# A change to a kernel

A Trainium2 kernel in raw Bass. Each change is traced through the code before it is run; then its result is given, and at the end why.

## The inputs

From the reference program:

~~~python
kernel_name = 'mk_gnn_resnorm_d2_gnn_r8_d2e7c8'
~~~

The reference program's inputs, by name, type and shape:

~~~text
x: float32 [6250, 64]
src: int32 [206250]
dst: int32 [206250]
edge_attr_64: float32 [206250, 64]
L0_gnn_W_l1: float32 [64, 128]
L0_gnn_b_l1: float32 [128]
L0_gnn_W_r1: float32 [64, 128]
L0_gnn_W_l2: float32 [128, 128]
L0_gnn_b_l2: float32 [128]
L0_gnn_W_r2: float32 [128, 128]
L0_gnn_W_out: float32 [128, 64]
L0_gnn_b_out: float32 [64]
L1_gnn_u: float32 [256, 64]
L1_gnn_W1a: float32 [128, 64]
L1_gnn_b1a: float32 [64]
L1_gnn_W1b: float32 [64, 64]
L1_gnn_b1b: float32 [64]
L1_gnn_W2a: float32 [192, 64]
L1_gnn_b2a: float32 [64]
L1_gnn_W2b: float32 [64, 64]
L1_gnn_b2b: float32 [64]
~~~

## The kernel

This version passes the check below. Parts that the changes do not touch are left out, as marked.

~~~python
from contextlib import ExitStack
import math
import concourse.bass as bass
from concourse import mybir
F32 = mybir.dt.float32
BF16 = mybir.dt.bfloat16
FP16 = mybir.dt.float16
I32 = mybir.dt.int32
I16 = mybir.dt.int16
ALU = mybir.AluOpType
ACT = mybir.ActivationFunctionType
AX_X = mybir.AxisListType.X
P = 128
N = 6250
E = 206250
F = 64
# ... lines 17 to 21 left out
SRC_BLOCKS = -(-N // P)
# ... lines 23 to 36 left out
SB_GROUPS = 56
# ... lines 38 to 46 left out
SETS = 2
# ... lines 48 to 51 left out
EG = 1024
EJ = EG // P
# ... lines 54 to 57 left out
DEEP = 6
RG = 5
NR = 8
# ... lines 61 to 64 left out
PWIN = 192
UT = 4
PRING = 4
BEFORE = 3 * (NSB - 1) + 3 - PG
UNIT_RING = 3
# ... lines 70 to 79 left out
def cell_runs(tiles):
    cuts = [0] + [b for b in range(1, NCELL) if tiles[b] != tiles[b - 1]] + [NCELL]
    runs = list(zip(cuts, cuts[1:]))
    return runs + [(NCELL, NCELL + 1)]
CELL_TILES = [cell_tiles(r) for r in range(NR)]
TILE_CELL = [b for tiles in CELL_TILES for b, n in enumerate(tiles) for _ in range(n)]
NTILES = len(TILE_CELL)
# ... lines 87 to 120 left out
assert sum(len(k) for k in SLOT_STEPS) == STEPS and sum(len(u) for u in UNIT_LOADS) == UNITS
assert FIN_ROOT + 5 < NEGC and step_slot(STEPS - 1) < LAST_STEP
assert SETS * CH == SBW and SB_GROUPS % SLOTS == SLOTS // 2
def build(nc, x, src, dst, edge_attr, Wl1, bl1, Wr1, Wl2, bl2, Wr2, Wout, bout,
          u, W1a, b1a, W1b, b1b, W2a, b2a, W2b, b2b, out):
    def dram(name, shape, dt):
        return nc.dram_tensor(name, shape, dt, kind="Internal").ap()
# ... lines 128 to 135 left out
    sorted_d = dram("sorted_edges", [NTILES * P + PRING * EG, F + 2], F32)
    with ExitStack() as ctx:
        def sb(name, shape, dt):
            return ctx.enter_context(nc.sbuf_tensor(name, shape, dt))
# ... lines 140 to 145 left out
        ar1 = sb("arena1", [P, 3 * SRC_BLOCKS * H // 2 + 2 * NCH * H + NCH * F], F32)
# ... lines 147 to 183 left out
        ident = sb("ident", [P, P], F32)
# ... lines 185 to 197 left out
        flag_i = sb("flag_i", [1, 2], I32)
# ... lines 199 to 206 left out
        Wedge = sb("Wedge", [P, 2 * F], F32)
# ... lines 208 to 218 left out
        base_i = sb("base_i", [1, NEG], I32)
# ... lines 220 to 225 left out
        src_i = over(0, EPP, I32)
        dst_i = over(4 * EPP, EPP, I32)
        lane_i = over(8 * EPP, EPP, I32)
        blk_i = over(12 * EPP, EPP, I32)
        grp_i = over(16 * EPP, EPP, I32)
        comb_rows = over(2 * SRC_BLOCKS * SBN, (RPP + HALO) * 2 * ROW, F32).rearrange("p (r c) -> p r c", c=2 * ROW)
# ... lines 232 to 234 left out
        x_rows = over(36 * EPP, SRC_BLOCKS * F, F32)
        x_rest = over(36 * EPP + 4 * SRC_BLOCKS * F, SRC_BLOCKS * F, F32)
        featT = over(0, NPAD, F32)
        sumT = over(4 * NPAD, NPAD, F32)
        ends = over(8 * NPAD, 2 * GE, I32).rearrange("p (a e) -> p a e", a=2)
        at = [0]
        at1 = [(DEEP - 2) * EJ * F]
        def edge_buf1(n, parts=P):
            w = ar1[0:parts, at1[0]:at1[0] + n]
            at1[0] += n
            return w
        def edge_buf(n, parts=P):
            w = A_raw[0:parts, 2 * at[0]:2 * (at[0] + n)].bitcast(F32)
            at[0] += n
            return w
        acc = edge_buf(N + PWIN, F + 1)
        gath = [edge_buf(EJ * F) for _ in range(DEEP)]
        attrT = [edge_buf(EJ * F) for _ in range(RING)]
        zs, ex, rl = ([edge_buf(EJ * F) for _ in range(2)] for _ in range(3))
        msg = [edge_buf(EJ * (F + 1)).rearrange("p (j f) -> p j f", j=EJ) for _ in range(RING)]
        hot = [edge_buf(EJ * WIN).rearrange("p (j n) -> p j n", j=EJ) for _ in range(RING)]
        attr = [edge_buf(EJ * F) for _ in range(2)]
        attr += [ar1[:, i * EJ * F:(i + 1) * EJ * F] for i in range(DEEP - 2)]
# ... lines 258 to 272 stand in the diff
        assert at1[0] <= 3 * SRC_BLOCKS * H // 2 + 2 * NCH * H + NCH * F
        in_window = zs[0].bitcast(mybir.dt.uint8)[:, 0:NEG * EJ]
        cnt_ps = [bank(f"cnt_ps{i}", [P, 512]) for i in range(2)]
        firsts_diag, ones_f = aggS[:, 0, 0:P], aggS[:, 1, 0:CH]
        coarse = cnt_ps[0][0:CH, 0:P]
        f16 = over(36 * EPP + 8 * SRC_BLOCKS * F, TROWS // P, I32).bitcast(I16)[:, 0:TROWS // P]
        hw = 3 * SRC_BLOCKS * H // 2
        pm_row = sb("pm_row", [P, PRING, EJ, F + 2], F32)
        hot_p.append(pm_row[:, :, :, :].rearrange("p k j f -> p (k j f)")[:, 0:UT * PWIN].rearrange("p (j n) -> p j n", j=UT))
        pm_ends = sb("pm_ends", [P, PRING, 2, EJ], I32)
        pm_cell = sb("pm_cell", [P, EJ], I32)
        pm_hot, pm_scan, pm_keep = (sb(n, [P, NCELL, EJ], FP16) for n in ("pm_hot", "pm_scan", "pm_keep"))
        pm_slot = sb("pm_slot", [P, NCELL, EJ], F32)
        pm_fits = sb("pm_fits", [P, NCELL, EJ], FP16)
# ... lines 287 to 299 stand in the diff
        h1m = [ar1[0:CH, hw + i * NCH * H:hw + (i + 1) * NCH * H].rearrange("p (c f) -> p c f", f=H) for i in range(2)]
        g2S = aggS[:, 0, :]
        h2T = aggS[:, 1, :]
        x2T = agg3S[0:F, 0, :]
# ... lines 304 to 311 left out
        src_cur = [sb(f"src_cur{i}", [P, EJ], I32) for i in range(DEEP)]
# ... lines 313 to 325 left out
        u_ps = bank("u_ps", [P, 512])
        v_ps = bank("v_ps", [P, 512])
        t_ps = bank("t_ps", [P, 512])
        t2_ps = bank("t2_ps", [P, 512])
        pads_set = sem("pads_set")
# ... lines 331 to 336 left out
        dve0 = sem("dve0")
# ... lines 338 to 387 left out
        pm_rows, PM_ROWS = x1_made, 3
        pm_blank, PM_BLANK = lane_moved, 1
        pm_const, PM_CONST = parts_found, 2
# ... lines 391 to 395 left out
        unit_in, UNIT_IN = [rows_ready, win_turned, rel_ready], [NSB, NSB + 1, (SETS + 1) * NSB + 1]
# ... lines 397 to 399 left out
        unit_turned, UNIT_TURNED = win_moved, 2 * NSB + 2
        unit_moved, UNIT_MOVED = hot_ready, NSB * SB_GROUPS
        lanes_spread, LANES_SPREAD = h_relu, NSB
        lanes_hot, LANES_HOT = win_dve, 2 * SETS * NSB
        unit_z, UNIT_Z = h_split, NSB
# ... lines 405 to 440 left out
        def _(sp):
# ... lines 442 to 466 left out
            for half in range(2):
                sp.dma_start(Wedge[half * F:(half + 1) * F, half * F:(half + 1) * F], W1a[F:2 * F, :]).then_inc(w2_in, 16)
# ... lines 469 to 482 left out
            def blank(r):
                n, top = sum(CELL_TILES[r]), sum(sum(t) for t in CELL_TILES[:r])
                sp.dma_start(sorted_d[top * P:(top + n) * P, :].rearrange("(p t) f -> p (t f)", p=P).rearrange("p (t f) -> p t f", f=2 * (F + 2)),
                             zrow[:, 0:4 * (F + 2)].bitcast(F32).unsqueeze(1).to_broadcast([P, n // 2, 2 * (F + 2)])).then_inc(pm_blank, 16)
# ... lines 487 to 595 left out
            def load_attr(h):
                g, k = PG + h, h % DEEP
                if h >= DEEP:
                    sp.wait_ge(attr_turned, h - DEEP + 1)
                if g < gE:
                    sp.dma_start(attr[k], edge_attr[g * EG:(g + 1) * EG, :].rearrange("(p j) f -> p (j f)", p=P)).then_inc(attr_in[k], 16)
                    return
# ... lines 603 to 613 stand in the diff
            sp.wait_ge(x2_kept, NSB)
            sp.wait_ge(p_stored, 16 * NSB)
            sp.dma_start(p_rows, p_d[0:SRC_BLOCKS * P, :].rearrange("(b p) f -> p b f", p=P)).then_inc(p_back, 16)
            for k in range(PRING):
# ... lines 618 to 659 left out
        def _(pool):
            pool.memset(dst_i, NO_NODE).then_inc(pads_set, 1)
            pool.memset(src_i, 0).then_inc(pads_set, 1)
            pool.memset(x_rows[:, whole * F:SRC_BLOCKS * F], 0.0).then_inc(pads_set, 1)
            pool.memset(Wedge[:, :], 0.0).then_inc(pads_set, 1)
            pool.memset(halo, 0.0).then_inc(pads_set, 1)
            pool.iota(iota_i[:, :], [[1, 512]], 0, 0).then_inc(iota_set, 1)
            pool.memset(ident[:, :], 0.0).then_inc(iota_set, 1)
# ... lines 668 to 672 left out
            pool.affine_select(out=ident[:, :], in_=ident[:, :], compare_op=ALU.not_equal, fill=1.0,
                               base=0, pattern=[[-1, P]], channel_multiplier=1).then_inc(iota_set, 1)
            pool.affine_select(out=cnt_sel[:, :], in_=cnt_sel[:, :], compare_op=ALU.not_equal, fill=1.0,
                               base=-F, pattern=[[0, 1]], channel_multiplier=1).then_inc(iota_set, 1)
# ... lines 677 to 728 left out
            pool.wait_ge(wide_out, 16)
            gather_windows(1)
            pool.wait_ge(first_in, 16 * WROWS)
            gather_fine(SOME, NSETS, fine_rest)
# ... lines 733 to 745 stand in the diff
                top = sum(sum(t) for t in CELL_TILES[:r])
                for b, e in cell_runs(tiles):
                    pool.iota(pm_first[:, r, b:e], [[(tiles + [1])[b], e - b]], top + sum(tiles[:b]), 0,
                              allow_small_or_imprecise_dtypes=True).then_inc(pm_const, 1)
# ... lines 750 to 766 left out
            for q in range(PG):
                k = q % PRING
                pool.wait_ge(pm_rows, PM_ROWS + q + 1)
                for j in range(EJ):
                    pool.indirect_dma_start(
                        out=sorted_d, out_offset=bass.IndirectOffsetOnAxis(ap=pm_to[:, k, j:j + 1], axis=0),
# ... lines 773 to 798 left out
            for k in range(DEEP):
                pool.wait_ge(idx_made, k + 1)
                gather(k, k)
                if k == 0:
                    pool.iota(iota_p, [[1, PWIN]], 1, 0, allow_small_or_imprecise_dtypes=True).then_inc(unit_set, 1)
# ... lines 804 to 829 left out
        def _(act):
# ... lines 831 to 838 left out
            act.activation(iota_code[:, :, :], iota_i[:, 0:P].unsqueeze(2).to_broadcast([P, P, 2]), ACT.Copy, bias=1.0).then_inc(consts, 1)
            act.activation(iota_w[:, :], iota_i[:, 0:WIN], ACT.Copy).then_inc(consts, 1)
            act.wait_ge(lane_made, 1)
            act.activation(comb[:, :, 0:ROW], lane_i.rearrange("p (r c) -> p r c", c=ROW), ACT.Copy).then_inc(lane_moved, 1)
            act.wait_ge(x_in, 32)
            act.activation(X12[:, :, 0:F], xr3, ACT.Copy).then_inc(x1_made, 1)
            act.wait_ge(lane_made, 2)
            act.activation(X12[:, :, F:2 * F], x_rest.rearrange("p (b f) -> p b f", f=F), ACT.Copy).then_inc(x1_made, 1)
            act.wait_ge(lane_made, 3)
            act.activation(X3[:, :, 0:F], x_rest.rearrange("p (b f) -> p b f", f=F), ACT.Copy).then_inc(x1_made, 1)
            def move_first(i):
                act.wait_ge(win_turned, i + 1)
                act.activation(laneT[:, i * CH:(i + 1) * CH], t2_ps[:, i * CH:(i + 1) * CH], ACT.Copy).then_inc(win_moved, 1)
                act.activation(codeT[:, i * CH:(i + 1) * CH], t2_ps[:, SBW + i * CH:SBW + (i + 1) * CH], ACT.Relu).then_inc(win_moved, 1)
            def move_windows(m):
                act.wait_ge(win_turned, m + 2)
                act.sem_inc(act_at, 1)
                act.activation(laneT[:, bass.ds(m * SBW, SBW)], t2_ps[:, 0:SBW], ACT.Copy).then_inc(win_moved, 1)
                act.activation(codeT[:, bass.ds(m * SBW, SBW)], t2_ps[:, SBW:2 * SBW], ACT.Relu).then_inc(win_moved, 1)
            def move_xT(m):
                act.wait_ge(xT_ready, m + 1)
                act.activation(xTs[0:F, :], t_ps[0:F, 0:SBN], ACT.Copy).then_inc(xT_moved, 1)
# ... lines 861 to 866 left out
            def move_agg(s, half):
                act.wait_ge(agg_ready, s + 1)
                act.activation(aggS[:, half, :], agg_ps[:, 0:SBN], ACT.Copy).then_inc(agg_moved, 1)
                act.activation(agg3S[:, half, :], agg3_ps[0:F + 1, 0:SBN], ACT.Copy).then_inc(agg_moved, 1)
            def move_group(s, half, b, k):
                act.wait_ge(groups_summed, (s * BODIES + b) * BG + (k + 1 + SLOTS))
                act.sem_inc(act_at, 1)
                act.activation(Asb(half)[:, :, bass.ds((b * BG + k) * GROUP, GROUP)].rearrange("p b (w j) -> p b w j", j=PAIR),
                               cnt_ps[k % 2][:, 0:SUB * CODES].rearrange("p (w b j) -> p b w j", w=SUB, j=PAIR),
                               ACT.Copy).then_inc(counts_moved, 1)
# ... lines 877 to 917 left out
            act.activation(WbT[:, 0:F], t_ps[0:F, 0:F], ACT.Copy, scale=SCALE).then_inc(wt_moved, 1)
# ... lines 919 to 927 left out
            def layer2(m, s=None, at=None):
                if not isinstance(m, int) or m < NSB - 1:
                    act.wait_ge(hT_turned, m + 1)
                    act.activation(hTs[:, :], t_ps[:, 0:SBN], ACT.Copy).then_inc(hT_moved, 1)
# ... lines 932 to 934 left out
                act.activation(h2T, t2_ps[:, 0:SBN], ACT.Copy).then_inc(h2_moved, 1)
# ... lines 936 to 940 left out
                act.activation(x2T, cnt_ps[1][0:F, 0:SBN], ACT.Copy).then_inc(x2_moved, 1)
                act.activation(x2all[:, bass.ds(at, 1), :, :].rearrange("p a c f -> p (a c) f"), x2c[:, :, :], ACT.Copy).then_inc(x2_kept, 1)
                if s == NSB - 1:
                    act.wait_ge(hT_turned, NSB)
                    act.activation(hTs[:, :], t2_ps[:, 0:SBN], ACT.Copy).then_inc(hT_moved, 1)
# ... lines 946 to 948 left out
            def move_agg2(s):
                act.wait_ge(agg2_ready, s + 1)
                act.activation(g2S, agg_ps[:, 0:SBN], ACT.Copy).then_inc(agg2_moved, 1)
# ... lines 952 to 959 left out
            with act.If_ne(act.to_reg(left), 0):
                general_begins(act)
                act.wait_ge(sums_done, 1)
                with act.Fori(0, NSB) as m:
                    act.wait_ge(h_ready, m + NSB)
                    act.sem_inc(act_at, 1)
                    act.activation(agg3S[:, 0, :], sumT[0:F + 1, bass.ds(m * SBN, SBN)], ACT.Copy).then_inc(agg_moved, 2)
                    move_xT(m + NSB)
                act.wait_ge(sums_done, 2)
                with act.Fori(0, NSB) as m:
                    act.wait_ge(u2_ready, m + NSB)
                    act.sem_inc(act_at, 1)
                    act.activation(g2S, sumT[:, bass.ds(m * SBN, SBN)], ACT.Copy).then_inc(agg2_moved, 1)
                    layer2(m + NSB, None, m)
                general_ends(act)
            def indices(h):
                act.activation(src_cur[h % DEEP][:, :], src_e[:, PG + h, :], ACT.Copy).then_inc(idx_made, 1)
            def move_attr(h):
# ... lines 978 to 980 left out
                act.activation(attrT[h % RING], t_ps[:, 0:EJ * F], ACT.Copy).then_inc(attr_moved, 1)
# ... lines 982 to 986 left out
                act.wait_ge(selu_act, 2 * h + 1)
                act.activation(ex[h % 2], rl[h % 2], ACT.Exp, bias=ln_alpha[:, 0:1], scale=-1.0).then_inc(selu_act, 1)
            def split_p(part):
                act.wait_ge(p_split, P_SPLIT + 2 * part) if part else act.wait_ge(p_back, P_BACK + 16)
# ... lines 991 to 1002 stand in the diff
                    act.wait_ge(unit_msg, UNIT_MSG + u - 1)
                act.activation(rl_p[u % 2], u_ps[:, 0:UT * F], ACT.Relu, scale=-1.0).then_inc(unit_selu, 1)
                act.wait_ge(unit_selu, UNIT_SELU + 2 * u + 1)
                act.activation(ex_p[u % 2], rl_p[u % 2], ACT.Exp, bias=ln_alpha[:, 0:1], scale=-1.0).then_inc(unit_selu, 1)
# ... lines 1007 to 1012 left out
            def fin_move(n):
# ... lines 1014 to 1016 left out
                act.activation(msgT4[n % 2][0:F, :], t2_ps[0:F, 0:SBN], ACT.Copy).then_inc(msg4_moved, 1)
# ... lines 1018 to 1027 left out
            act.activation(acc[:, :], zrow[0:F + 1, 0:1].to_broadcast([F + 1, N + PWIN]), ACT.Copy).then_inc(acc_zero, 1)
# ... lines 1029 to 1060 left out
            with act.If_ne(act.to_reg(left), 0):
                edges_end(act)
                with act.Fori(0, NEG) as g:
                    act.wait_ge(ge_added, g + 1)
                    act.sem_inc(act_at, 1)
                    act.activation(src_cur[0][:, :], src_e[:, bass.ds(g, 1), :].rearrange("p a j -> p (a j)"), ACT.Copy).then_inc(ge_idx, 1)
                    act.wait_ge(ge_turned, g + 1)
                    act.activation(attrT[0], t_ps[:, 0:EJ * F], ACT.Copy).then_inc(ge_moved, 1)
# ... lines 1069 to 1075 left out
        def _(pe):
# ... lines 1077 to 1079 left out
            def turn_first(i):
# ... lines 1081 to 1084 left out
                pe.transpose(t2_ps[:, SBW + i * CH:SBW + (i + 1) * CH], rel[:, 1, i, :], ident[0:CH, 0:CH]).then_inc(win_turned, 1)
# ... lines 1086 to 1192 left out
            pe.matmul(t2_ps[0:1, 0:1], chk[0:CH, 0:1], ones_c[0:CH, :], start=True, stop=True, skip_group_check=True).then_inc(chk_sum, 1)
            pe.transpose(t_ps[0:F, 0:F], W1bs[:, :], ident[0:F, 0:F])
            pe.matmul(v_ps[0:F, 0:1], W1bs[:, :], shift_b[:, 0:1], start=True, stop=True, skip_group_check=True).then_inc(wt_turned, 1)
# ... lines 1196 to 1201 left out
            pe.matmul(t2_ps[0:F + 1, 2 * F:3 * F], WbT[:, :], W2am[:, :], start=True, stop=True, skip_group_check=True).then_inc(wts_ready, 1)
            pe.wait_ge(wts_made, 5)
            def place_group(q):
# ... lines 1205 to 1207 left out
                pe.matmul(t_ps[:, SBN:SBN + NCELL], ones16[:, :], pm_seen[:, i % 2, :], start=False, stop=True, skip_group_check=True).then_inc(pm_off, 1)
# ... lines 1209 to 1258 left out
            def layer2(m, b, half, arrived=None):
                chunks = [slice(c * CH, (c + 1) * CH) for c in range(NCH)]
                if b == 0:
                    pe.wait_ge(gl_in, arrived) if arrived is not None else pe.wait_ge(hx_in[half], (m - half) * 16 + 32 + 16 * half)
                    if arrived is None:
                        pe.wait_ge(pm_rows, PM_ROWS + 3 * m + 3 - BEFORE)
# ... lines 1265 to 1268 left out
                    for c in range(NCH):
                        ins = pe.matmul(u_ps[0:CH, c * H:(c + 1) * H], g2S[:, chunks[c]], Wl2s[:, :], start=True, stop=True)
                    ins.then_inc(u2_ready, 1)
                if b == 1:
                    pe.wait_ge(hT_moved, m + 1)
                    for c in range(NCH):
                        ins = pe.matmul(v_ps[0:CH, c * H:(c + 1) * H], hTs[:, chunks[c]], Wr2s[:, :], start=True, stop=True)
                    ins.then_inc(v2_ready, 1)
                if b == 2:
                    pe.wait_ge(h2_ready, m + 1)
                    for c in range(NCH):
                        ins = pe.transpose(t2_ps[:, chunks[c]], hs[:, c, :], ident[0:CH, 0:CH])
# ... lines 1281 to 1286 left out
                if b == 5:
                    pe.wait_ge(x2_ready, m + 3)
                    pe.sem_inc(pe_at, 1)
                    for c in range(NCH):
                        ins = pe.transpose(cnt_ps[1][0:F, chunks[c]], x2c[:, c, :], ident[0:CH, 0:CH])
# ... lines 1292 to 1314 left out
            pe.matmul(t2_ps[:, 0:NEG], ones_r[:, :], base_f, start=True, stop=True).then_inc(bases_ready, 1)
            pe.matmul(t2_ps[:, 256:256 + NR * NCELL], ones16[:, :], pm_total[:, :, :], start=True, stop=True, skip_group_check=True).then_inc(bases_ready, 1)
            pe.wait_ge(chkB_made, 3)
            pe.matmul(t2_ps[0:1, 0:1], chk[:, 7:8], ones_c[:, :], start=True, stop=True).then_inc(chkB_sum, 1)
            def turn_attr(h):
# ... lines 1320 to 1323 left out
                for c in range(EJ // 2):
                    ins = pe.transpose(t_ps[:, c * P:(c + 1) * P], attr[k][:, c * P:(c + 1) * P], ident[:, :])
                ins.then_inc(attr_turned, 1)
            def attr_product(h):
# ... lines 1328 to 1330 left out
                for c in range(EJ // 2):
                    ins = pe.matmul(cnt_ps[h % 2][:, c * P:(c + 1) * P], attrT[h % RING][:, c * P:(c + 1) * P], Wedge[:, :], start=True, stop=True)
                ins.then_inc(z_ready, 1)
            def window_sums(h):
                pe.wait_ge(msg_made, h + 1)
                if h >= 1:
                    pe.wait_ge(acc_added, CONV_ADDS[h - 1])
                for j in range(EJ):
                    ins = pe.matmul(agg3_ps[0:F + 1, 0:WIN], msg[h % RING][:, j, :], hot[h % RING][:, j, :], start=(j == 0), stop=(j == EJ - 1))
# ... lines 1340 to 1366 stand in the diff
                            ins = pe.matmul(u_ps[:, j * F:(j + 1) * F], lane_p[u % 2][:, a, j * P:(j + 1) * P], P3[:, 2 * b + a, part, :],
                                            start=False, stop=(part == 2), skip_group_check=True)
                ins.then_inc(unit_z, 1)
            def unit_sums(u):
# ... lines 1371 to 1374 left out
                for j in range(UT):
                    ins = pe.matmul(agg_ps[0:F + 1, 0:PWIN], msg_p[u % 2][:, j, :], hot_p[u % 2][:, j, :],
                                    start=(j == 0), stop=(j == UT - 1), skip_group_check=True)
                ins.then_inc(unit_summed, 1)
            def fin_sums(n):
# ... lines 1380 to 1384 left out
                for c in range(NCH):
                    ins = pe.matmul(u_ps[0:CH, c * F:(c + 1) * F], acc[:, m * SBN + c * CH:m * SBN + (c + 1) * CH], Wc[:, :], start=True, stop=True)
                ins.then_inc(m_ready, 1)
            def fin_turn(n):
                pe.wait_ge(unit_moved, UNIT_MOVED + UNITS)
# ... lines 1390 to 1392 left out
                for c in range(NCH):
                    ins = pe.transpose(t2_ps[0:F, c * CH:(c + 1) * CH], msg4[n % 2][:, c, :], ident[0:CH, 0:CH])
                ins.then_inc(msg4_turned, 1)
            def fin_product(n):
# ... lines 1397 to 1400 left out
                for c in range(NCH):
                    ins = pe.matmul(v_ps[0:CH, c * F:(c + 1) * F], msgT4[n % 2][:, c * CH:(c + 1) * CH], W2bs[:, :], start=True, stop=True)
# ... lines 1403 to 1461 left out
        def _(dve):
            n0 = [0]
            def step(ins):
                n0[0] += 1
                ins.then_inc(dve0, 1)
                dve.wait_ge(dve0, n0[0])
# ... lines 1468 to 1472 left out
            dve.tensor_tensor(firsts_diag, ident[:, :], dst_i[:, 0:1].to_broadcast([P, P]), ALU.mult).then_inc(firsts_made, 1)
# ... lines 1474 to 1485 left out
            dve.tensor_scalar(lane_i, src_i, P - 1, None, ALU.bitwise_and).then_inc(lane_made, 1)
            dve.tensor_scalar(blk_i, src_i, 7, None, ALU.arith_shift_right).then_inc(dve0, 1)
# ... lines 1488 to 1492 left out
            def find_windows(m):
# ... lines 1494 to 1504 left out
                if first:
                    for i in range(SETS):
                        dve.tensor_scalar(rows[:, i, :], iota_w[0:CH, 0:WROWS], start[:, i:i + 1], None, ALU.add).then_inc(dve0, 1)
                    n0[0] += SETS
                    dve.wait_ge(dve0, n0[0])
# ... lines 1510 to 1564 left out
            def layer(m, at=None):
# ... lines 1566 to 1577 left out
                if general:
                    dve.wait_ge(h_stored, m * 64)
                    dve.tensor_tensor(hv[:, :, :], ht[:, :, :], grid(v_ps, H), ALU.add).then_inc(relu_made, 1)
                    dve.wait_ge(relu_made, at + 1)
                    dve.tensor_scalar(hs[:, :, :], hv[:, :, :], 0.0, None, ALU.max).then_inc(h_ready, 1)
                else:
                    if not isinstance(m, int) or m > 0:
                        dve.wait_ge(h_relu, m)
                    dve.tensor_tensor(hv[:, :, :], ht[:, :, :], grid(v_ps, H), ALU.add).then_inc(h_ready, 1)
            dve.wait_ge(consts, 2)
            step(dve.memset(zero_c[:, :], 0.0))
            step(dve.tensor_scalar(code0[:, :], code0[:, :], float(CODES), -1.0, ALU.mult, ALU.add))
# ... lines 1590 to 1620 left out
            dve.tensor_scalar(flag_i[0:1, 0:1], t2_ps[0:1, 0:1], float(E), None, ALU.not_equal).then_inc(flags, 1)
            dve.wait_ge(w2_in, 16 * 18)
            dve.tensor_scalar(u0b[:, :], shift_b[:, :], 0.0, u0[:, 0:1], ALU.mult, ALU.add).then_inc(wts_made, 1)
            dve.wait_ge(wt_turned, 1)
            dve.tensor_tensor(WbT[:, F:F + 1], v_ps[0:F, 0:1], b1bcol[:, :], ALU.add).then_inc(wts_made, 1)
            dve.wait_ge(wts_ready, 1)
            dve.tensor_tensor(c2[:, :], t2_ps[0:CH, 0:F], b2as[:, :], ALU.add).then_inc(wts_made, 1)
            dve.tensor_copy(Wc[:, :], t2_ps[0:F + 1, 2 * F:3 * F]).then_inc(wts_made, 1)
            dve.tensor_scalar(W2bs[0:F, :], W2bs[0:F, :], SCALE, None, ALU.mult)
            dve.tensor_tensor(W2bs[F:F + 1, :], t2_ps[F:F + 1, F:2 * F], b2bs[F:F + 1, :], ALU.add).then_inc(wts_made, 1)
            def normalise(link, to, var, std, m):
                link(dve.tensor_reduce(st[:, 0, :], yv[:, :, :], AX_X, ALU.add))
                link(dve.tensor_scalar(st[:, 1, :], st[:, 0, :], -1.0 / F, None, ALU.mult))
                link(dve.tensor_tensor(yd[:, :, :], yv[:, :, :], wide(st[:, 1, :], F), ALU.add))
                link(dve.tensor_tensor(yv[:, :, :], yd[:, :, :], yd[:, :, :], ALU.mult))
# ... lines 1636 to 1638 left out
            def sort_group(q):
# ... lines 1640 to 1642 left out
                step(dve.tensor_scalar(pm_cell[:, :], of, 8, None, ALU.arith_shift_right))
                dve.scalar_tensor_tensor(pm_row[:, k, :, F], pm_cell[:, :], -float(CELL), of, ALU.mult, ALU.add)
                dve.tensor_scalar(pm_row[:, k, :, F + 1], to, pm_below[:, r:r + 1], None, ALU.subtract)
                step(dve.tensor_tensor(pm_hot[:, :, :], iota_w[:, 0:NCELL].unsqueeze(2).to_broadcast([P, NCELL, EJ]),
                                       pm_cell[:, :].unsqueeze(1).to_broadcast([P, NCELL, EJ]), ALU.is_equal))
                dve.tensor_tensor_scan(pm_scan[:, :, :].rearrange("p b j -> p (b j)"), pm_keep[:, :, :].rearrange("p b j -> p (b j)"),
                                       pm_hot[:, :, :].rearrange("p b j -> p (b j)"), 0.0, ALU.mult, ALU.add).then_inc(pm_scanned, 1)
            def slot_group(q):
                r, i, k = q // RG, q % RG, q % PRING
                dve.wait_ge(pm_off, PM_OFF + q + 1)
                step(dve.tensor_tensor(pm_slot[:, :, :], pm_scan[:, :, :], t_ps[:, SBN:SBN + NCELL].unsqueeze(2).to_broadcast([P, NCELL, EJ]), ALU.add))
                step(dve.scalar_tensor_tensor(pm_fits[:, :, :], pm_slot[:, :, :], 1.0 / P, pm_first[:, r, 1:NCELL + 1].unsqueeze(2).to_broadcast([P, NCELL, EJ]),
                                              ALU.mult, ALU.is_le))
                step(dve.tensor_tensor(pm_fits[:, :, :], pm_fits[:, :, :], pm_hot[:, :, :], ALU.mult))
# ... lines 1657 to 1663 stand in the diff
                    step(dve.tensor_copy(pm_seen[:, 0, :], pm_first[:, r + 1, 0:NCELL]))
            def layer2(m, half, at=None, s=None):
                i = [0]
                at = m if at is None else at
# ... lines 1668 to 1672 left out
                if last:
                    dve.wait_ge(v2_ready, m + 1)
                    link(dve.tensor_tensor(hv[:, :, :], grid(v_ps, H), every(bl2s[:, :], H), ALU.add))
                link(dve.tensor_tensor(inv_c[:, :], inv[:, bass.ds(at, 1), :].rearrange("p a c -> p (a c)"), zero_c[:, :], ALU.add))
                dve.wait_ge(u2_ready, m + 1)
                link(dve.tensor_tensor(ht[:, :, :], grid(u_ps, H), wide(inv_c[:, :], H), ALU.mult))
                if not last:
                    dve.wait_ge(v2_ready, m + 1)
                    link(dve.tensor_tensor(hv[:, :, :], grid(v_ps, H), every(bl2s[:, :], H), ALU.add))
# ... lines 1682 to 1694 left out
                dve.tensor_tensor(x2c[:, :, :], yd[:, :, :], wide(st[:, 0, :], F), ALU.mult).then_inc(x2_ready, 1)
# ... lines 1696 to 1698 left out
                dve.wait_ge(pq_ready, m + 1)
                pq = grid(agg3_ps, 2 * F)
                dve.tensor_tensor(q2all[:, bass.ds(at, 1), :, :].rearrange("p a c f -> p (a c) f"), pq[:, :, F:2 * F], every(c2[:, :], F), ALU.add)
                if not isinstance(m, int) or m > 0:
# ... lines 1703 to 1709 stand in the diff
            for q in range(3 - BEFORE):
                slot_group(q)
                sort_group(q + 1)
            for s in range(1, NSB + 1):
# ... lines 1714 to 1754 left out
            half_way = float((PWIN - WIN) // 2)
            step(dve.tensor_tensor(base_off, bases, bases[:, :, 0:1].to_broadcast([1, NR, RG]), ALU.subtract))
            step(dve.tensor_scalar(base_off, base_off, -half_way, None, ALU.add))
            step(dve.tensor_tensor(base_off, base_off, base_off, ALU.mult))
            step(dve.tensor_scalar(base_off, base_off, half_way * half_way, None, ALU.is_le))
            step(dve.tensor_reduce(chk_p[0:1, 0:1], base_off.rearrange("a r i -> a (r i)"), AX_X, ALU.add))
            full_cells = pm_slot[:, :, :].rearrange("p b j -> p (b j)")[:, 0:NR * NCELL].rearrange("p (r b) -> p r b", b=NCELL)
            step(dve.scalar_tensor_tensor(full_cells, t2_ps[:, 256:256 + NR * NCELL].rearrange("p (r b) -> p r b", b=NCELL), 1.0 / P,
                                          pm_first[:, :, 1:NCELL + 1], ALU.mult, ALU.is_le))
            step(dve.tensor_reduce(chk_p[:, 1:2], pm_slot[:, :, :].rearrange("p b j -> p (b j)")[:, 0:NR * NCELL], AX_X, ALU.add))
            step(dve.tensor_tensor(chk_p[0:1, 2:3], chk_p[0:1, 0:1], chk_p[0:1, 1:2], ALU.add))
            dve.tensor_tensor(drel, dst_e, t2_ps[:, 0:NEG].unsqueeze(2).to_broadcast([P, NEG, EJ]), ALU.subtract).then_inc(drel_made, 1)
# ... lines 1767 to 1770 left out
            dve.tensor_scalar(in_window, flat, float(WIN), None, ALU.is_ge, ALU.add, accum_out=chk[:, 6:7]).then_inc(chkB_made, 1)
# ... lines 1772 to 1774 left out
            step(dve.tensor_tensor(chk_p[0:1, 0:1], t2_ps[0:1, 0:1], chk_p[0:1, 2:3], ALU.add))
            for n in range(FIN_EARLY):
                late = slice(fin_group(n), NEG)
                step(dve.tensor_scalar(early_groups[:, late], base_f[:, late], float((FIN_NODES[n] + 1) * SBN), None, ALU.is_ge, ALU.add,
                                       accum_out=early_bases[:, n:n + 1]))
            step(dve.tensor_copy(early_bases[:, FIN_EARLY:], chk_p[0:1, 0:1]))
            step(dve.tensor_reduce(chk_p[0:1, 1:2], early_bases[:, :], AX_X, ALU.add))
            dve.tensor_scalar(flag_i[0:1, 1:2], chk_p[0:1, 1:2], float(E + PG + NR * NCELL + sum(NEG - fin_group(n) for n in range(FIN_EARLY))), None,
                              ALU.not_equal).then_inc(flagB, 1)
            dve.wait_ge(acc_zero, RING + 1)
            step(dve.memset(agg3S[F:F + 1, :, :], 1.0))
# ... lines 1786 to 1789 left out
            def make_hot(h):
                if h >= RING:
                    dve.wait_ge(seg_ready, h - RING + 1)
                dve.tensor_tensor(hot[h % RING], agg3_ps[:, WIN:2 * WIN].unsqueeze(1).to_broadcast([P, EJ, WIN]),
                                  drel[:, PG + h, :].unsqueeze(2).to_broadcast([P, EJ, WIN]), ALU.is_equal).then_inc(hot_made, 1)
# ... lines 1795 to 1798 left out
            def add_window(g, width, sums, n):
                if n > 1:
                    dve.wait_ge(acc_added, n - 1)
                base = dve.value_load(base_i[0:1, g:g + 1], min_val=0, max_val=N - 1)
                win_acc = acc[:, bass.ds(base, width)]
# ... lines 1804 to 1808 left out
                dve.wait_ge(p_split, P_SPLIT + 2 * part + 1)
                dve.tensor_tensor(p_rows, p_rows, P3[:, :, part, :], ALU.subtract).then_inc(p_split, 1)
            def make_lanes(u):
                dve.wait_ge(lanes_spread, LANES_SPREAD + u + 1)
                if u >= 2:
# ... lines 1814 to 1820 stand in the diff
                dve.wait_ge(unit_selu, UNIT_SELU + 2 * u + 2)
                z3, e3 = (b.rearrange("p (j f) -> p j f", f=F) for b in (u_ps[:, 0:UT * F], ex_p[u % 2]))
                dve.scalar_tensor_tensor(msg_p[u % 2][:, :, 0:F], z3, 0.0, e3, ALU.max, ALU.add).then_inc(unit_msg, 1)
            def add_unit(u):
                dve.wait_ge(unit_summed, UNIT_SUMMED + u + 1)
                add_window(RG * UNIT_RANGE[u], PWIN, agg_ps[0:F + 1, 0:PWIN], UNIT_ADDS[u])
            def fin_terms(n):
                m = FIN_NODES[n]
                dve.wait_ge(m_ready, n + 1)
                dve.tensor_tensor(zm4[n % 2], grid(u_ps, F), wide(inv[:, m, :], F), ALU.mult).then_inc(zm_made, 1)
# ... lines 1831 to 1841 left out
            def fin_add(n):
# ... lines 1843 to 1846 left out
                dve.tensor_tensor(x2all[:, m, :, :], grid(v_ps, F), x2all[:, m, :, :], ALU.add).then_inc(y_kept, 1)
            def fin_centre(n):
                m, i = FIN_NODES[n], n % NSB
                dve.wait_ge(y_kept, n + 1)
                step(dve.tensor_reduce(st4[:, 0, i, :], x2all[:, m, :, :], AX_X, ALU.add))
                step(dve.tensor_scalar(st4[:, 1, i, :], st4[:, 0, i, :], -1.0 / F, None, ALU.mult))
# ... lines 1853 to 1856 left out
            def fin_inverse(first, end, roots):
                cols = slice(first % NSB, (end - 1) % NSB + 1)
                dve.wait_ge(std4, roots)
                step(dve.reciprocal(st4[:, 0, cols, :], st4[:, 2, cols, :]))
            def fin_rows(n):
                m = FIN_NODES[n]
                dve.tensor_tensor(x2all[:, m, :, :], x2all[:, m, :, :], wide(st4[:, 0, n % NSB, :], F), ALU.mult).then_inc(row_made, 1)
# ... lines 1864 to 1871 left out
            step(dve.tensor_copy(agg3_ps[:, WIN:2 * WIN], iota_w[:, :]))
            for h in range(NEGC):
# ... lines 1874 to 1876 left out
                if h == 1:
                    dve.wait_ge(unit_set, UNIT_SET + 3)
                    step(dve.tensor_copy(agg_ps[:, PWIN:2 * PWIN], iota_p))
# ... lines 1880 to 1909 left out
            with dve.If_ne(dve.to_reg(left), 0):
# ... lines 1911 to 1913 left out
                def general_edges(g, arrived):
# ... lines 1915 to 1923 left out
                    with dve.Fori(0, P) as e:
                        for j in range(EJ):
                            to = dve.value_load(dst_row[0:1, bass.ds(e * EJ + j, 1)], min_val=0, max_val=N + WIN - 1)
                            dve.tensor_tensor(acc[:, bass.ds(to, 1)], acc[:, bass.ds(to, 1)],
                                              (u_ps, v_ps)[j // 4][0:F + 1, bass.ds(e + (j % 4) * P, 1)], ALU.add).then_inc(ge_col, 1)
# ... lines 1929 to 1939 left out
def kernel(**inputs):
# ... lines 1941 to 1946 left out
    for name in _INS:
        a = _np.ascontiguousarray(inputs[name])
        arrays[f"in_{name}_dram"] = a
        args.append(nc.dram_tensor(f"in_{name}_dram", a.shape, _mybir.dt.from_np(a.dtype), kind="ExternalInput").ap())
# ... lines 1951 to 1954 left out
~~~

## The check

Each version is built for the chip and then run in the instruction-level simulator with its race detector on. The run must end, and the outputs must be finite and agree with the reference within bounds. A version can fail by a data race, a semaphore race, a deadlock, NaN or inf, wrong values, a read of memory that it has not written, or a refusal by the build. The simulator fills memory that was never written with NaN and refuses most reads of bytes that still belong to an earlier tile. The race detector takes semaphore waits and drains, with what follows from them, as order. Queue order serves between TensorE's matmuls and transposes, except in the row-tile case below; on another engine it does not order a compute instruction's write after an earlier compute instruction's read, whatever the distance. It also counts as data races, when nothing orders them, two engines on one PSUM bank and 32-partition quadrant, reads included; two matmuls from different row tiles of one tiling mode into one bank and quadrant; and two Pool instructions in which different Q7 cores both read or both write the same 16 partitions, the cores being counted from each operand's start partition. A wait on an engine's compute instruction covers its earlier compute instructions. Most reads of SBUF or PSUM bytes last written under another tensor's name are refused, padding included.

## Change 1, to the kernel above

~~~diff
--- before.py
+++ after.py
@@ -258,15 +258,15 @@
         dst_row = edge_buf(EG, 1).bitcast(I32)
         msg_p = [edge_buf(UT * (F + 1)).rearrange("p (j f) -> p j f", j=UT) for _ in range(2)]
         ex_p, rl_p = ([edge_buf(UT * F) for _ in range(2)] for _ in range(2))
-        endsT = [edge_buf(P // 2, 2 * UT).bitcast(BF16) for _ in range(2)]
+        endsT = [edge_buf(UT * P // 2, F + 1).bitcast(BF16)[F:F + 1, :] for _ in range(2)]
+        attrT_p = [edge_buf(UT * P, F)]
         assert at[0] * 4 <= 4 * SRC_BLOCKS * SBN
         P3 = edge_buf1(SRC_BLOCKS * 3 * F // 2).bitcast(BF16).rearrange("p (b a f) -> p b a f", a=3, f=F)
         p_at = at1[0]
         p_rows = edge_buf1(SRC_BLOCKS * F).rearrange("p (b f) -> p b f", f=F)
         at1[0] = p_at
-        attr_p = [edge_buf1(UT * F) for _ in range(UNIT_RING)]
-        ends_p = [edge_buf1(2 * UT) for _ in range(UNIT_RING)]
-        attrT_p = [edge_buf1(UT * F) for _ in range(UNIT_RING)]
+        rows_p = [edge_buf1(UT * (F + 2)).rearrange("p (j f) -> p j f", j=UT) for _ in range(UNIT_RING)]
+        attrT_p.append(edge_buf1(UT * P, F))
         lane_p = [edge_buf1(2 * UT * P // 2).bitcast(BF16).rearrange("p (a n) -> p a n", a=2) for _ in range(2)]
         hot_p = [edge_buf1(UT * PWIN).rearrange("p (j n) -> p j n", j=UT)]
         iota_p = edge_buf1(PWIN)
@@ -287,13 +287,14 @@
         pm_rank, pm_else = (sb(n, [P, EJ], F32) for n in ("pm_rank", "pm_else"))
         pm_own = sb("pm_own", [P, PRING, EJ], F32)
         pm_to = sb("pm_to", [P, PRING, EJ], I32)
+        pm_place, pm_lane, pm_tile, pm_part = (sb(n, [P, EJ], I32) for n in ("pm_place", "pm_lane", "pm_tile", "pm_part"))
         pm_seen = sb("pm_seen", [P, 2, NCELL], FP16)
         pm_total = sb("pm_total", [P, NR, NCELL], FP16)
         pm_first = sb("pm_first", [P, NR, NCELL + 1], F32)
         pm_dst = sb("pm_dst", [P, NR], I32)
         pm_below = sb("pm_below", [P, NR], F32)
         before, ones16 = sb("before", [P, P], FP16), sb("ones16", [P, P], FP16)
-        pick = sb("pick", [2 * UT, UT, P], BF16)
+        pick = sb("pick", [F + 1, P], BF16)
         lane_col = sb("lane_col", [P, 2], F32)
         base_off = ht[0:1, :, :].rearrange("p c f -> p (c f)")[:, 0:PG].rearrange("p (r i) -> p r i", i=RG)
         chk_p = sb("chk_p", [P, 3], F32)
@@ -603,11 +604,11 @@
                 sp.dma_start(attr[k][0:ETAIL // EJ, :], edge_attr[te:te + ETAIL // EJ * EJ, :].rearrange("(p j) f -> p (j f)", j=EJ)).then_inc(attr_in[k], 16)
                 sp.dma_start(attr[k][ETAIL // EJ:ETAIL // EJ + 1, 0:ETAIL % EJ * F], edge_attr[te + ETAIL // EJ * EJ:E, :].rearrange("(p j) f -> p (j f)", p=1)).then_inc(attr_in[k], 16)
             def load_unit(u):
-                k, rows_u = u % UNIT_RING, sorted_d[u * UT * P:(u + 1) * UT * P, :].rearrange("(j p) f -> p j f", p=P)
+                k = u % UNIT_RING
                 if u >= UNIT_RING:
                     sp.wait_ge(lanes_hot, LANES_HOT + u - UNIT_RING + 1)
-                sp.dma_start(attr_p[k].rearrange("p (j f) -> p j f", f=F), rows_u[:, :, 0:F]).then_inc(unit_in[k], 16)
-                sp.dma_start(ends_p[k].rearrange("p (j a) -> p j a", a=2), rows_u[:, :, F:F + 2]).then_inc(unit_in[k], 16)
+                sp.dma_start(rows_p[k].rearrange("p j f -> p (j f)"),
+                             sorted_d[u * UT * P:(u + 1) * UT * P, :].rearrange("(p j) f -> p (j f)", p=P)).then_inc(unit_in[k], 16)
             te = gE * EG
             for h in range(DEEP):
                 load_attr(h)
@@ -733,13 +734,11 @@
             pool.memset(before[:, :], 1.0).then_inc(pm_const, 1)
             pool.memset(ones16[:, :], 1.0).then_inc(pm_const, 1)
             pool.memset(pm_keep[:, :, :], 1.0).then_inc(pm_const, 1)
-            pool.memset(pick[:, :, :], 0.0).then_inc(pm_const, 1)
+            pool.memset(pick[:, :], 1.0).then_inc(pm_const, 1)
             pool.wait_ge(pm_const, PM_CONST + 4)
             pool.affine_select(out=before[:, :], in_=before[:, :], compare_op=ALU.is_gt, fill=0.0,
                                base=0, pattern=[[1, P]], channel_multiplier=-1).then_inc(pm_const, 1)
             pool.memset(pm_keep[:, :, 0:1], 0.0).then_inc(pm_const, 1)
-            pool.affine_select(out=pick[:, :, :], in_=pick[:, :, :], compare_op=ALU.not_equal, fill=1.0,
-                               base=0, pattern=[[-2, UT], [0, P]], channel_multiplier=1).then_inc(pm_const, 1)
             pool.iota(lane_col[:, :], [[P, 2]], 0, 1, allow_small_or_imprecise_dtypes=True).then_inc(pm_const, 1)
             pool.iota(pm_own[:, :, :], [[EG, PRING], [1, EJ]], NTILES * P + 1, EJ, allow_small_or_imprecise_dtypes=True).then_inc(pm_const, 1)
             for r, tiles in enumerate(CELL_TILES):
@@ -991,12 +990,11 @@
                 act.activation(P3[:, :, part, :], p_rows, ACT.Copy).then_inc(p_split, 1)
             def move_unit(u):
                 act.wait_ge(unit_turned, UNIT_TURNED + u + 1)
-                if u >= UNIT_RING:
-                    act.wait_ge(unit_z, UNIT_Z + u - UNIT_RING + 1)
                 if u >= 2:
+                    act.wait_ge(unit_z, UNIT_Z + u - 1)
                     act.wait_ge(lanes_spread, LANES_SPREAD + u - 1)
-                act.activation(attrT_p[u % UNIT_RING], t2_ps[:, 0:UT * F], ACT.Copy)
-                act.activation(endsT[u % 2], t2_ps[0:2 * UT, UT * F:UT * F + P], ACT.Copy).then_inc(unit_moved, 1)
+                act.activation(attrT_p[u % 2], t2_ps[0:F, :], ACT.Copy)
+                act.activation(endsT[u % 2], t2_ps[F:F + 1, :], ACT.Copy).then_inc(unit_moved, 1)
             def unit_selu_parts(u):
                 act.wait_ge(unit_z, UNIT_Z + u + 1)
                 if u >= 2:
@@ -1340,27 +1338,23 @@
                 ins.then_inc(seg_ready, 1)
             def turn_unit(u):
                 k = u % UNIT_RING
-                pe.wait_ge(unit_in[k], UNIT_IN[k] + 32 * (u // UNIT_RING + 1))
+                pe.wait_ge(unit_in[k], UNIT_IN[k] + 16 * (u // UNIT_RING + 1))
                 if u >= 1:
                     pe.wait_ge(unit_moved, UNIT_MOVED + u)
-                for c in range(UT // 2):
-                    pe.transpose(t2_ps[:, c * P:(c + 1) * P], attr_p[k][:, c * P:(c + 1) * P], ident[:, :])
-                pe.transpose(t2_ps[0:2 * UT, UT * F:UT * F + P], ends_p[k], ident[:, :]).then_inc(unit_turned, 1)
+                for j in range(UT):
+                    ins = pe.transpose(t2_ps[0:F + 2, j * P:(j + 1) * P], rows_p[k][:, j, :], ident[:, :])
+                ins.then_inc(unit_turned, 1)
             def spread_lanes(u):
                 pe.wait_ge(unit_moved, UNIT_MOVED + u + 1)
                 if u >= 1:
                     pe.wait_ge(lanes_hot, LANES_HOT + u)
-                for j in range(UT):
-                    ins = pe.matmul(v_ps[:, j * P:(j + 1) * P], pick[:, j, :], endsT[u % 2], start=True, stop=True)
-                ins.then_inc(lanes_spread, 1)
+                pe.matmul(v_ps[:, :], pick[F:F + 1, :], endsT[u % 2], start=True, stop=True).then_inc(lanes_spread, 1)
             def unit_product(u):
                 pe.wait_ge(lanes_hot, LANES_HOT + u + 1)
                 if u >= 1:
                     pe.wait_ge(unit_msg, UNIT_MSG + u)
                 for j in range(UT):
-                    c = j // 2
-                    if j % 2 == 0:
-                        pe.matmul(u_ps[:, c * P:(c + 1) * P], attrT_p[u % UNIT_RING][:, c * P:(c + 1) * P], Wedge[:, :], start=True, stop=False, skip_group_check=True)
+                    pe.matmul(u_ps[:, j * F:(j + 1) * F], attrT_p[u % 2][:, j * P:(j + 1) * P], Wedge[0:F, 0:F], start=True, stop=False, skip_group_check=True)
                     b = TILE_CELL[u * UT + j]
                     for a in range(2 if 2 * b + 1 < SRC_BLOCKS else 1):
                         for part in range(3):
@@ -1657,7 +1651,13 @@
                 step(dve.tensor_tensor(pm_slot[:, :, :], pm_slot[:, :, :], pm_fits[:, :, :], ALU.mult))
                 step(dve.tensor_reduce(pm_rank[:, :], pm_slot[:, :, :].rearrange("p b j -> p j b"), AX_X, ALU.add))
                 step(dve.scalar_tensor_tensor(pm_else[:, :], pm_rank[:, :], 0.0, pm_own[:, k, :], ALU.is_equal, ALU.mult))
-                dve.scalar_tensor_tensor(pm_to[:, k, :], pm_rank[:, :], -1.0, pm_else[:, :], ALU.add, ALU.add).then_inc(pm_rows, 1)
+                step(dve.scalar_tensor_tensor(pm_place[:, :], pm_rank[:, :], -1.0, pm_else[:, :], ALU.add, ALU.add))
+                dve.tensor_scalar(pm_lane[:, :], pm_place[:, :], P - 1, None, ALU.bitwise_and).then_inc(dve0, 1)
+                n0[0] += 1
+                step(dve.tensor_scalar(pm_tile[:, :], pm_place[:, :], 7, None, ALU.arith_shift_right))
+                step(dve.tensor_scalar(pm_tile[:, :], pm_tile[:, :], UT - 1, None, ALU.bitwise_and))
+                step(dve.scalar_tensor_tensor(pm_part[:, :], pm_lane[:, :], float(UT - 1), pm_place[:, :], ALU.mult, ALU.add))
+                dve.scalar_tensor_tensor(pm_to[:, k, :], pm_tile[:, :], -float(P - 1), pm_part[:, :], ALU.mult, ALU.add).then_inc(pm_rows, 1)
                 to = pm_seen[:, (i + 1) % 2, :] if i < RG - 1 else pm_total[:, r, :]
                 step(dve.tensor_tensor(to, pm_seen[:, i % 2, :], pm_scan[:, :, EJ - 1], ALU.add))
                 if i == RG - 1 and r < NR - 1:
@@ -1703,7 +1703,7 @@
                     dve.wait_ge(p_stored, m * 16)
                 dve.tensor_tensor(pc[:, :, :], pq[:, :, 0:F], every(b1as[:, :], F), ALU.add).then_inc(p_ready, 1)
             dve.wait_ge(pm_dst_in, PM_DST_IN + 16)
-            dve.wait_ge(pm_const, PM_CONST + 9 + sum(len(cell_runs(t)) for t in CELL_TILES))
+            dve.wait_ge(pm_const, PM_CONST + 8 + sum(len(cell_runs(t)) for t in CELL_TILES))
             step(dve.tensor_scalar(pm_below[:, :], pm_dst[:, :], -1.0, None, ALU.add))
             step(dve.tensor_copy(pm_seen[:, 0, :], pm_first[:, 0, 0:NCELL]))
             sort_group(0)
@@ -1814,7 +1814,7 @@
                     dve.wait_ge(unit_summed, UNIT_SUMMED + u - 1)
                     dve.wait_ge(unit_z, UNIT_Z + u - 1)
                 dve.tensor_tensor(hot_p[u % 2], agg_ps[:, PWIN:2 * PWIN].unsqueeze(1).to_broadcast([P, UT, PWIN]),
-                                  ends_p[u % UNIT_RING].rearrange("p (j a) -> p j a", a=2)[:, :, 1].unsqueeze(2).to_broadcast([P, UT, PWIN]), ALU.is_equal)
+                                  rows_p[u % UNIT_RING][:, :, F + 1].unsqueeze(2).to_broadcast([P, UT, PWIN]), ALU.is_equal)
                 dve.tensor_scalar(lane_p[u % 2][:, 0, :], v_ps[:, :], lane_col[:, 0:1], None, ALU.is_equal)
                 dve.tensor_scalar(lane_p[u % 2][:, 1, :], v_ps[:, :], lane_col[:, 1:2], None, ALU.is_equal).then_inc(lanes_hot, 1)
             def make_unit_message(u):
~~~

### Trace

1. The hunks in order.
- Arena: `endsT` moves to partition 64, 512 bf16 columns. `attrT_p` becomes two [64, 512] buffers, one in `A_raw` and one in `ar1`. `rows_p` (3 x 264 words) replaces `attr_p` and `ends_p`.
- Constants: four [P, 8] I32 tensors are added, and `pick` becomes [65, 128].
- `load_unit`: one DMA in `(p j)` layout, +16 on `unit_in[k]`.
- Pool: `pick` memset to 1.0, one affine_select removed.
- `move_unit`: reads `t2_ps[0:F, :]` and `t2_ps[F:F + 1, :]`, with a `unit_z` wait at distance 2.
- PE: four transposes into `t2_ps`, one matmul into `v_ps`, a K=64 product per tile into `u_ps`.
- `slot_group`: permutes row numbers into `pm_to`.
- `pm_const` wait 9 becomes 8; `make_lanes` reads `rows_p[..][:, :, F + 1]`.

2. Space. `edge_buf` growth is (2x256 + 512) - 2x64 = 896 words, against `at[0] * 4 <= 4 * SRC_BLOCKS * SBN`. SBN, RING and WIN are in left-out lines. 56 groups of 8 would give SBN 448 (14 x 448 = 6272 = 49 x 128). The window check with `half_way = (192 - WIN)/2` fits WIN = 48. The limit is then 21952 words.
With RING = 3 the words are: acc 6442, gath 3072, attrT 1536, zs/ex/rl 3072, msg 1560, hot 1152, attr 1024, dst_row 1024, msg_p 520, ex_p/rl_p 1024, new buffers 1024. The sum is 21450 words, 85800 of 87808 bytes. RING = 4 would already have overflowed before the change (21970). On these inferred values it fits by 2008 bytes.
`ar1` goes from 1560 to 792 + 512 = 1304 words. Separate tensors gain 128 bytes and lose 768.

3. Do the row numbers agree with the new load? Partition p, slot j of unit u holds row 512u + 4p + j. In `slot_group`, place = 512u + 128t + l. `pm_part` = 3l + place and `pm_to` = -127t + `pm_part` = 512u + t + 4l.
For place 0 the result is 0. For 129 (t=1, l=1): 129 + 3 - 127 = 5 = 4x1 + 1. For 511 (t=3, l=127): 511 + 381 - 381 = 511. The map is one to one inside 512 rows, so tile j of a unit keeps exactly its former edges, and `TILE_CELL[u * UT + j]` stays right.

4. Dump rows: rank 0 gives place = NTILES*128 + own, with own in 0..4095. `UNIT_RANGE[u]` gives every unit one range, so NTILES is a whole number of fours unless left-out lines differ. The area is then whole 512-row blocks and the map stays within `NTILES * P + PRING * EG`. The zeroed regions cover ranges, so the unit reads hit written rows.

5. Arithmetic and order of the added VectorE work. The numbers are below 6x10^4, below the 2^24 that the Trainium skill's VectorE page gives for exact integers in fp32. The AND and shift act on I32 tensors. The skill also says that queue order does not save a read after write on this engine.
`pm_place` is stepped. `pm_lane` adds 1 to dve0 with `n0[0] += 1`, and the following `step` waits for both. The `pm_tile` AND and `pm_part` are each stepped before `pm_to`. The next group's overwrites come after `step(dve.tensor_tensor(to, ...))`, whose wait covers the `pm_to` reads. `pm_rows` still sits on the writer of `pm_to`, so the scatter reads finished offsets.

6. Pool counts: four memsets make `PM_CONST + 4`. Afterwards come affine_select, the keep memset, `lane_col` and `pm_own`: four more, hence 8 plus the cell runs. `pick` is wholly 1.0 on partitions 0-64, before the DVE wait.

7. Loading: unit 0 waits UNIT_IN + 16, unit 3 UNIT_IN + 32, with one DMA each. Slot reuse waits for `lanes_hot` of u-3. That increment follows the `hot_p` read, and needs the spread, the move and the turn of the same unit. All readers of `rows_p[k]` are therefore done. A unit row is 4 x 66 = 264 contiguous floats on both sides.

8. Turning: `rows_p[k][:, j, :]` is [128, 66], and the output [66, 128] at columns 128j fills 512 fp32, one bank. Does the wider write destroy live columns? `t2_ps[:, 256:456]` held cell totals, read by the stepped `full_cells`, ahead of `drel_made`. The old turn already overwrote 0:256 on all partitions, including those bases, and 256:384 on partitions 0-7. The totals newly overwritten, in columns 256:456, share the same reader, which precedes the reader of columns 0:NEG. Later turns wait `unit_moved`, and `fin_turn` waits for all units. No new overlap appears.

9. Moving: attributes land on partitions 0-63 and column F on partition 64, with input and output partitions equal. The lane number is 0..255, exact in bf16. `unit_z >= UNIT_Z + u - 1` means product u-2 finished: u=2 waits one, u=3 waits two. That matches the two-deep `attrT_p`. The `lanes_spread` wait protects `endsT` the same way.

10. Spreading: `pick[F:F + 1, :]` and `endsT` both start at partition 64, an allowed row position, both bf16. K=1, M=128, N=512 fits one bank. Column 128j + l gets the lane of row l of tile j, the layout `make_lanes` compares with `lane_col`. Reuse waits `lanes_hot`, so other readers and row tiles of `v_ps` are separated in this sequence.

11. Product: `attrT_p` [64, 128] times `Wedge[0:F, 0:F]`, which is W1a[F:2F] by the half=0 DMA. Each j starts a group with start=True and completes its lane matmuls before the next j. The skill's PSUM page says a start clears bits over the bank and not data, so earlier tiles' finished sums survive. Each K=128 accumulation finds its bits set on all 128 partitions. Queue order serves between these TensorE writes, since K=64 and K=128 are not two row tiles of one mode.

12. `hot_p`: in0 is PSUM, in1 is SBUF column F+1 starting at partition 0. One PSUM tensor input is legal. Zero rows still carry 0 against an iota from 1.

13. Can the tighter `unit_z` wait deadlock? move(u) needs product(u-2), which needs lanes(u-2) and message(u-3), and so ACT's selu(u-3) before move(u). PE must also issue product(u-2) before spread(u) and turn(u+1). `make_lanes(u)` already needs product(u-2), and spread(u) needs lanes(u-1), hence product(u-3). The step order is in left-out lines. A usual turn(n), spread(n-1), product(n-2) order satisfies the PE part, but the ACT part cannot be settled here.

14. Weighing. Numbering, layouts, counters, reuse distances and operands all agree. Two risks remain: the arena total, which fits only on inferred constants, and the slot order behind the shorter `attrT_p` ring. The riskiest new access is the ACT write of `attrT_p[u % 2]`, closed by `act.wait_ge(unit_z, UNIT_Z + u - 1)`. The forecast is a pass, with deadlock the nearest alternative.

Verdict before the run: it passes the check (chance of passing: 82 in 100).

### Result

The version failed with a data race.

~~~text
RaceCondition: Single-core race (core 0)
WRITE(arena1) without proper synchronization with prior op WRITE(arena1) which is Pool instruction #550, but this WRITE is only synchronized with Pool instructions through #218.
Prior Instruction I-2781 :  PL Iota out=[dt.float32@arena1_set+9848:[[10688, 128], [1, 192]]] pattern=[[1, 192]] base=1 channel_multiplier=0  update:S[pads_set]++1
Current Instruction I-521 :  SP DMACopy wait:S[p_stored]>=224 out=[dt.float32@arena1_set+6752:[[10688, 128], [64, 49], [1, 64]]] in=[dt.float32@source_terms_set:[[256, 32], [8192, 49], [1, 256]]] queue=qSPDynamicHW mode=Copy oob_is_err=True cce_op=AluOpType.bypass single_packet=False dst_dge_shape=(262144, 4, 256, 49, 1048576, 32, 0, 1) ant_dge_precooked=False  update:S[part_in2]+=16
~~~

## Trying a fix

The prior write, Pool's `iota` of `iota_p`, covers words 9848 to 10039 of `arena1`; the current one, SP's load of `p_rows`, covers 6752 to 9887. The load is ordered after Pool only through #218, the `iota` is #550, and 40 words overlap. `p_rows` is an alias: `at1[0] = p_at` hands its words out again. Before the change 1560 + 1024 + 768 = 3352 words stood ahead of `iota_p`, past the 3136 of `p_rows`. With `rows_p` (792) and one `attrT_p` (512) only 3096 do. `iota_p` is written early, so it must lie beyond the alias. Skipping `UT * F` words restores its former start, 10104, and so its former neighbours in `h1m`. Nothing printed follows `iota_p` in this arena.

~~~diff
--- before.py
+++ after.py
@@ -270,4 +270,5 @@
         lane_p = [edge_buf1(2 * UT * P // 2).bitcast(BF16).rearrange("p (a n) -> p a n", a=2) for _ in range(2)]
         hot_p = [edge_buf1(UT * PWIN).rearrange("p (j n) -> p j n", j=UT)]
+        at1[0] += UT * F
         iota_p = edge_buf1(PWIN)
         assert at1[0] <= 3 * SRC_BLOCKS * H // 2 + 2 * NCH * H + NCH * F
~~~

`iota_p` now covers 10104 to 10295, clear of `p_rows`, which ends at 9887, and inside the 10688 words of the arena. That is the place it held in the passing version, so its order against `h1m` is unchanged. `lane_p` and `hot_p` still move inside the alias, where their likely waits on the split already served. What remains is what the race hid: the shorter `unit_z` distance in `move_unit` against the left-out step order, and the K=64 product beside K=128 ones. Chance of passing: 77 in 100.

The patched version passed the check.

The pass confirms that moving `iota_p` clear of `p_rows` cures the fault; the patched version was not run on a chip. It skips 256 words in the carving and keeps all of the change. "it must lie beyond the alias" is too strong: carving `iota_p` before `P3` would also separate the two. That `lane_p` and `hot_p` wait on the split rests on left-out lines; the passing run reported no race there.

## Why change 1 failed

The race detector takes semaphore waits and drains, with what follows from them, as order; two engines' writes to shared bytes need one. Before the change only disjoint bytes protected these lines: the iota follows `idx_made`, the load `x2_kept` and `p_stored`.

A chip could be harmed too: the load can overwrite 40 window numbers before their copy to `agg_ps`, or the iota can spoil block 48, features 24 to 63, before the P split. The Trainium skill's architecture page calls unsynchronised access to the same memory a real hazard.

The trace in hindsight. Step 2 went wrong. It computed "`ar1` goes from 1560 to 792 + 512 = 1304 words" correctly, then used it only as a space total. A smaller overlay passed for a safe one, although every buffer carved after it moves down 256 words.

The first hunk printed the rewind, `at1[0] = p_at`, and `SRC_BLOCKS * F` gave the end to compare with. The early writer was also printed: `if k == 0:` before the iota of `iota_p`, after the `idx_made` wait in that loop.

Step 8's "No new overlap appears" holds for the PSUM columns it examined, but no step asked it of `arena1`. Step 14 therefore missed the risk that decided the run. The deadlock left open in step 13 did not occur in the patched version, which keeps the same `move_unit` waits.

To carry over. When a change resizes or reorders buffers carved after an allocator is rewound over a live buffer, recompute the range of every later buffer against that live buffer's range. An unchanged buffer can slide into it, and is safe there only if its accesses are ordered with the live buffer's.
